# A change to a kernel

A Trainium2 kernel in raw Bass. Each change is traced through the code before it is run; then its result is given, and at the end why.

## The inputs

From the reference program:

~~~python
kernel_name = 'mk_seq_postln_d1_jaxref_r4_360aa1'
_drawn_inputs = setup_inputs
def setup_inputs(seed: int=0):
    np.random.seed(seed)
    _w = jnp.asarray
    def _L0_attn_setup():
        import math
        import jax, jax.numpy as jnp
        import numpy as np
        EPS_SUM = 1e-07
        EPS_NORM = 1e-12
        def _l2norm(x, axis):
            n = jnp.sqrt(jnp.sum(x * x, axis=axis, keepdims=True))
            return x / jnp.maximum(n, EPS_NORM)
        key = jax.random.key(seed)
        ks = jax.random.split(key, 5)
        b, N, C = (4, 1024, 256)
        x = jax.random.normal(ks[0], (b, N, C), dtype=jnp.float32)
        Wqkv = jax.random.normal(ks[1], (C, 3 * C), dtype=jnp.float32) / math.sqrt(C)
        bqkv = jax.random.normal(ks[2], (3 * C,), dtype=jnp.float32) * 0.01
        Wln = jax.random.normal(ks[3], (C, C), dtype=jnp.float32) / math.sqrt(C)
        bln = jax.random.normal(ks[4], (C,), dtype=jnp.float32) * 0.01
        return {'x': x, 'Wqkv': Wqkv, 'bqkv': bqkv, 'Wln': Wln, 'bln': bln}
    _L0_attn_in = _L0_attn_setup()
    def _L0_ffn_setup():
        import jax, jax.numpy as jnp
        import numpy as np
        B, S, D = (4, 1024, 256)
        E, H = (16, 128)
        key = jax.random.key(seed)
        k0, k1, k2, k3 = jax.random.split(key, 4)
        std = 1.0 / np.sqrt(D)
        input_tensor = jax.random.normal(k0, (B, S, D), dtype=jnp.float32)
        expert_sel = jax.random.normal(k1, (E, D), dtype=jnp.float32) * std
        keys = jax.random.normal(k2, (E, D, H), dtype=jnp.float32) * std
        values = jax.random.normal(k3, (E, H, D), dtype=jnp.float32) * (1.0 / np.sqrt(E * H))
        return {'input_tensor': input_tensor, 'expert_sel': expert_sel, 'keys': keys, 'values': values}
    _L0_ffn_in = _L0_ffn_setup()
    _d = {'L0_attn_x': _L0_attn_in['x'], 'L0_attn_Wqkv': _L0_attn_in['Wqkv'], 'L0_attn_bqkv': _L0_attn_in['bqkv'], 'L0_attn_Wln': _L0_attn_in['Wln'], 'L0_attn_bln': _L0_attn_in['bln'], 'L0_ffn_expert_sel': _L0_ffn_in['expert_sel'], 'L0_ffn_keys': _L0_ffn_in['keys'], 'L0_ffn_values': _L0_ffn_in['values']}
    _x0 = _d['L0_attn_x']
    _d['L0_attn_x'] = jax.random.normal(jax.random.fold_in(jax.random.key(seed), 1), (8, 1024, 256), dtype=_x0.dtype)
    del _x0
    return _d
def setup_inputs(seed=0):
    import zlib
    import numpy as np
    out = dict(_drawn_inputs(seed))
    spreads = {}
    factors = {'L0_attn_bln': 8.0}
    for name, (base, spread) in spreads.items():
        noise = np.random.default_rng([zlib.crc32(name.encode()), seed]).standard_normal(out[name].shape)
        drawn = base * np.exp(spread * noise) if base else spread * noise
        out[name] = jnp.asarray(drawn.astype(out[name].dtype))
    for name, factor in factors.items():
        out[name] = (out[name] * factor).astype(out[name].dtype)
    return out
~~~

## The kernel

This version passes the check below. Parts that the changes do not touch are left out, as marked.

~~~python
from contextlib import ExitStack
import concourse.bass as bass
from concourse import mybir
F32 = mybir.dt.float32
F32R = mybir.dt.float32r
ALU = mybir.AluOpType
ACT = mybir.ActivationFunctionType
AX_X = mybir.AxisListType.X
P = 128
B, N, C = 8, 1024, 256
E, H = 16, 128
M = C // P
T = N // P
GT = 4
GN = GT * P
G = T // GT
STEPS = G * E
LAG = 1
EPS_SUM = 1e-7
EPS_NORM = 1e-12
EPS_LN = 1e-5
LIFT = 2.0 ** 20
WPIECES = 8
WPIECE = 2 * M * E * H // WPIECES
PLAN = {
# ... lines 26 to 29 left out
    16: [("QK", 6), ("GG", 5)], 17: [("QK", 7)], 18: [("OT", 0), ("GG", 6)],
    19: [("OT", 1), ("GG", 7), ("KS", 0)], 21: [("QT", 0), ("KV", 0)], 22: [("QT", 1), ("Y", 0)],
    23: [("Y", 1), ("XT", 0)], 24: [("Y", 2), ("XT", 1)], 25: [("Y", 3), ("XT", 2)], 26: [("XT", 3)],
    28: [("LG", 0)],
}
RING_KINDS = ("QT", "Y", "XT", "LG", "OT", "KS", "KV")
SPLIT_XT = {4: 0, 8: 1}
SPLIT_X = {5: 0, 10: 1, 13: 2, 16: 3}
BIAS_X = {9: 0, 14: 1, 28: 2, 29: 3}
SCALE_Q = {19: (0,), 20: (1,), 21: (2, 3), 30: (4, 5), 31: (6, 7)}
FIRST_STEP = min(SPLIT_XT)
LAST_STEPS = 5
PIECE_STEPS = (6, 8, 10, 12, 14, 17, 19, 21)
def batch_offset(kind, a):
    if kind in ("Y", "XT"):
        return int(a < GT)
    if kind == "QT":
        return int(a < T // 4)
    if kind == "LG":
        return 1 - a
    return 1
def stages(it, s):
    out = []
    for kind, a in PLAN.get(s, ()):
        if kind == "OT":
            g = 0 if s >= E else -1
            if 0 <= G * it + g < G * B:
                out.append((kind, a, g))
        elif 0 <= it + batch_offset(kind, a) < B:
            out.append((kind, a, batch_offset(kind, a)))
    return out
def ring_uses():
    return [(it, s, kind, a, off) for it in range(-1, B + 1) for s in range(STEPS)
            if not (it < 0 and s < FIRST_STEP) for kind, a, off in stages(it, s) if kind in RING_KINDS]
RING = ring_uses()
RING_AT = {u[:4]: n for n, u in enumerate(RING)}
def build_program(nc, x, xT, wqk, wvT, wln, b_qk, b_v, b_ln, esel, keys, values, ident_in, out):
    with ExitStack() as ctx:
        def sb(name, shape, dt=F32):
            return ctx.enter_context(nc.sbuf_tensor(name, shape, dt))
        def bank(name):
            return ctx.enter_context(nc.psum_tensor(name, [P, 512], F32))
        def sem(name):
            return ctx.enter_context(nc.semaphore(name))
        keys_h, keys_l = sb("keys_h", [P, M, E, H], F32R), sb("keys_l", [P, M, E, H], F32R)
        vals_h, vals_l = sb("vals_h", [P, E, C], F32R), sb("vals_l", [P, E, C], F32R)
        wqk_h, wqk_l = sb("wqk_h", [P, M, 2 * C], F32R), sb("wqk_l", [P, M, 2 * C], F32R)
        wvl_h, wvl_l = sb("wvl_h", [P, M, C], F32R), sb("wvl_l", [P, M, C], F32R)
        esel_h, esel_l = sb("esel_h", [P, M, P], F32R), sb("esel_l", [P, M, P], F32R)
        qk_bias = sb("qk_bias", [P, 2 * C])
        bvl = sb("bvl", [P, C])
        out_bias = sb("out_bias", [P, C])
        ident = sb("ident", [P, P])
        ones = sb("ones", [P, P])
        eps_ln = sb("eps_ln", [P, 1])
        x_raw = sb("x_raw", [P, T, C])
        xT_raw = sb("xT_raw", [P, M, GN])
# ... lines 87 to 105 left out
        kvw = y
        x1 = sb("x1", [P, T, C])
        x1T_h, x1T_l = sb("x1T_h", [P, G, M, GN], F32R), sb("x1T_l", [P, G, M, GN], F32R)
        sel = sb("sel", [E, GN])
        sel_rows = sb("sel_rows", [P, E // 4, GN])
        sel_all = sb("sel_all", [P, 2, GN])
        gated = sb("gated", [P, GN])
        gated_h, gated_l = sb("gated_h", [P, 2, GN], F32R), sb("gated_l", [P, 2, GN], F32R)
        oT = sb("oT", [P, M, GN])
        z = sb("z", [P, 2, 2, C])
        z_stats, z_mv = sb("z_stats", [P, 2, 2, 6]), sb("z_mv", [P, 2, 2, 2])
        z_std, z_rstd = sb("z_std", [P, 2, 2]), sb("z_rstd", [P, 2, 2])
        w_stage = [t[:].rearrange("p a n -> p (a n)") for t in (oT, sel_all)]
        wqk_raw = x1[:, 0:4, :].rearrange("p (m a) c -> p m a c", m=M)
        wvT_raw, wln_raw = x1[:, 4:6, :], x1[:, 6:8, :]
        wqk_mean = sb("wqk_mean", [P, 6])
        bqk_raw = z[:, 0, :, :]
        bln_raw = z[:, 1, 0, :]
        bv_col = sb("bv_col", [P, M])
        bv_wide = y[:, 0].rearrange("p (m n) -> p m n", m=M)
        esel_raw = sb("esel_raw", [P, M, E])
        up_bank = [bank("up_bank0"), bank("up_bank1")]
        down_bank = [bank("down_bank0"), bank("down_bank1")]
        qk_bank, g_bank = bank("qk_bank"), bank("g_bank")
        ring_bank = [bank("ring_bank0"), bank("ring_bank1")]
        (w_qk_in, w_v_in, w_ln_in, bias_in, small_in) = map(sem, (
            "w_qk_in", "w_v_in", "w_ln_in", "bias_in", "small_in"))
        piece_in = [sem("piece_in0"), sem("piece_in1")]
        piece_hi, piece_lo = sem("piece_hi"), sem("piece_lo")
        setup_dve, means_made, setup_pe, setup_act, constants_set = map(sem, (
            "setup_dve", "means_made", "setup_pe", "setup_act", "constants_set"))
        x_in, xT_in = [sem("x_in0"), sem("x_in1")], sem("xT_in")
        xT_hi, xT_lo = sem("xT_hi"), sem("xT_lo")
# ... lines 139 to 154 left out
        logits_made, sel_made, rows_in = map(sem, ("logits_made", "sel_made", "rows_in"))
        sel_spread, up_made, gate_applied, gated_hi, gated_lo, down_made = map(sem, (
            "sel_spread", "up_made", "gate_applied", "gated_hi", "gated_lo", "down_made"))
        o_copied = sem("o_copied")
        (o_transposed, z_added, z_stated, z_aggregated, z_rooted, z_inverted, out_made) = map(sem, (
# ... lines 160 to 163 left out
        def tile(b, t):
            return b * T + (t + 1)
        def pair(b, p):
            return b * (T // 2) + (p + 1)
        def half(b, h):
            return b * G + (h + 1)
        def out_pair(it, goff, p):
            return it * (2 * G) + (goff * 2 + p + 1)
        def at_least(eng, sm, count):
            if not isinstance(count, int) or count > 0:
                eng.wait_ge(sm, count)
        def stand_at(eng, sm, count):
            at_least(eng, sm, count)
            if not isinstance(count, int):
                eng.sem_inc(stood, 1)
        def ring_place(it, s, kind, a):
            rep = it if isinstance(it, int) else 1
            n = RING_AT[(rep, s, kind, a)]
            if n < 2:
                return ring_bank[n % 2], None, 0
            pit, ps, pkind, pa, poff = RING[n - 2]
            b = it + (pit - rep) + poff
            if pkind == "OT":
                return ring_bank[n % 2], z_added, out_pair(it + (pit - rep), poff, pa)
            read = {"QT": lambda: (qT_lo, pair(b, pa)), "Y": lambda: (y_added, tile(b, pa)),
                    "XT": lambda: (x1T_lo, tile(b, pa)), "LG": lambda: (sel_made, half(b, pa)),
                    "KS": lambda: (cols_copied, b + 1), "KV": lambda: (kv_summed, b * M + M)}[pkind]()
            return (ring_bank[n % 2],) + read
        def ring_of(it, s, kind, a):
            rep = it if isinstance(it, int) else 1
            return ring_bank[RING_AT[(rep, s, kind, a)] % 2]
        def planned(it, s, kinds):
            return [(k, a, off) for k, a, off in stages(it if isinstance(it, int) else 1, s) if k in kinds]
        def has(it, off, lo=0):
            return not isinstance(it, int) or lo <= it + off < B
        def run(eng, step):
            for s in range(FIRST_STEP, STEPS):
                step(-1, s)
            for s in range(STEPS):
                step(0, s)
            with eng.Fori(1, B - 1) as it:
                for s in range(STEPS):
                    step(it, s)
            for s in range(STEPS):
                step(B - 1, s)
            for s in range(LAST_STEPS):
                step(B, s)
        def it_is(it, s, first):
            return isinstance(it, int) and it < 0 and s == first
        def step_exists(it, s, lag=0):
            return not isinstance(it, int) or 0 <= it * STEPS + s - lag < B * STEPS
        def step_no(it, s, lag=0):
            return it * STEPS + (s - lag)
        x_dram = x.rearrange("b (p t) c -> b p t c", t=T)
        out_dram = out.rearrange("b (p t) c -> b p t c", t=T)
        keys_flat = [keys_h[:].rearrange("p m e h -> p (m e h)"), keys_l[:].rearrange("p m e h -> p (m e h)")]
        vals_flat = [vals_h[:].rearrange("p e c -> p (e c)"), vals_l[:].rearrange("p e c -> p (e c)")]
        def piece(i, part):
            flat = keys_flat if i < WPIECES // 2 else vals_flat
            i %= WPIECES // 2
            return flat[part][:, i * WPIECE:(i + 1) * WPIECE]
        block = ctx.enter_context(nc.Block())
        @block.sync
        def _(sp):
            def load_half(it, h):
                at_least(sp, xT_lo, half(it + 1, h) - 1)
                sp.dma_start(xT_raw[:], xT[it + 1, :, h]).then_inc(xT_in, 16)
                at_least(sp, y_added, tile(it, GT * h + GT - 1))
                sp.dma_start(x_raw[:, GT * h:GT * h + GT],
                             x_dram[it + 1, :, GT * h:GT * h + GT]).then_inc(x_in[h], 16)
            def store_pair(it, goff, p):
                at_least(sp, out_made, 2 * out_pair(it, goff, p))
                g = goff % G
                b = it + (goff - g) // G
                t = GT * g + 2 * p
                sp.dma_start(out_dram[b, :, t:t + 2], z[:, p]).then_inc(stored[p], 16)
            def move_rows(it, off, g):
                stand_at(sp, sel_made, half(it + off, g))
                at_least(sp, sel_spread, (it + off) * STEPS + g * E)
                for j in range(4):
                    sp.dma_start(sel_rows[0:P:32, j], sel[j:E:4, :]).then_inc(rows_in, 16)
            sp.dma_start(xT_raw[:], xT[0, :, 0]).then_inc(xT_in, 16)
            sp.dma_start(wqk_raw, wqk).then_inc(w_qk_in, 16)
            sp.dma_start(bqk_raw, b_qk.partition_broadcast(P)).then_inc(bias_in, 16)
            sp.dma_start(x_raw[:, 0:GT], x_dram[0, :, 0:GT]).then_inc(x_in[0], 16)
            sp.dma_start(wvT_raw, wvT).then_inc(w_v_in, 16)
            sp.dma_start(wln_raw, wln).then_inc(w_ln_in, 16)
            for dst, src in ((bln_raw, b_ln.partition_broadcast(P)), (bv_col[:], b_v), (esel_raw[:], esel),
                             (ident[:], ident_in)):
                sp.dma_start(dst, src).then_inc(small_in, 16)
            load_half(-1, 1)
            for i in range(WPIECES):
                if i >= 2:
                    sp.wait_ge(piece_lo, i - 1)
                src = keys if i < WPIECES // 2 else values
                j = i % (WPIECES // 2)
                sp.dma_start(w_stage[i % 2], src[:, j * WPIECE:(j + 1) * WPIECE]).then_inc(piece_in[i % 2], 16)
            def step(it, s):
                if s == 0 and has(it, 1):
                    load_half(it, 0)
                if s == 7 and has(it, 1) and not (isinstance(it, int) and it < 0):
                    load_half(it, 1)
                for kind, a, off in planned(it, s, ("LG", "OT")):
                    if kind == "LG":
                        move_rows(it, off, a)
                    else:
                        store_pair(it, off, a)
            run(sp, step)
            for p in range(2):
                sp.wait_ge(stored[p], 16 * G * B)
        @block.gpsimd
        def _(pool):
            nc.gpsimd.memset(ones[:], 1.0).then_inc(constants_set, 1)
            nc.gpsimd.memset(eps_ln[:], EPS_LN).then_inc(constants_set, 1)
            nc.gpsimd.memset(esel_h[:].bitcast(F32), 0.0).then_inc(constants_set, 1)
            nc.gpsimd.memset(esel_l[:].bitcast(F32), 0.0).then_inc(constants_set, 1)
            for i in range(WPIECES):
                pool.wait_ge(piece_hi, i + 1)
                nc.gpsimd.tensor_tensor(piece(i, 1), w_stage[i % 2], piece(i, 0).bitcast(F32),
                                        ALU.subtract).then_inc(piece_lo, 1)
            def spread_group(grp):
                pool.wait_ge(rows_in, grp * 64 + 64)
                for e in range(E):
                    stand_at(pool, gate_applied, grp * E + (e - 1))
                    i, j = divmod(e, 4)
                    nc.gpsimd.partition_broadcast(sel_all[:, e % 2], sel_rows[32 * i:32 * i + 1, j],
                                                  P).then_inc(sel_spread, 1)
            pool.wait_ge(piece_lo, WPIECES)
            spread_group(0)
            with pool.Fori(1, B * G) as grp:
                spread_group(grp)
        @block.scalar
        def _(act):
            def copy(dst, src, **kw):
                return nc.scalar.activation(dst, src, ACT.Copy, **kw)
            def setup_hi():
                act.wait_ge(setup_dve, 3)
                copy(wqk_h[:], wqk_raw.rearrange("p m a c -> p m (a c)")).then_inc(setup_act, 1)
                act.wait_ge(setup_pe, 1)
                copy(wvl_h[:].rearrange("p m c -> p (m c)"), down_bank[0][:]).then_inc(setup_act, 1)
                act.wait_ge(constants_set, 4)
                act.wait_ge(small_in, 64)
                copy(esel_h[:, :, 0:E], esel_raw[:]).then_inc(setup_act, 1)
            def weights_hi(i):
                act.wait_ge(piece_in[i % 2], 16 * (i // 2 + 1))
                copy(piece(i, 0), w_stage[i % 2]).then_inc(piece_hi, 1)
            def split_hi(it, s):
                if s in SPLIT_XT and has(it, 1):
                    h = SPLIT_XT[s]
                    at_least(act, xT_in, (it + 1) * (16 * G) + 16 * (h + 1))
                    at_least(act, y_projected, tile(it, GT * h + GT - 1))
                    copy(xT_h[:, h], xT_raw[:]).then_inc(xT_hi, 1)
                if s in SPLIT_X and has(it, 1):
                    i = SPLIT_X[s]
                    at_least(act, x_in[i // 2], (it + 1) * 16 + 16)
                    at_least(act, g_added, tile(it + 1, 2 * i - 1))
                    copy(x_h[:], x_raw[:, 2 * i:2 * i + 2]).then_inc(x_hi, 1)
# ... lines 321 to 333 left out
            def k_normalised_hi(b, t):
                n = tile(b, t)
                act.wait_ge(k_scaled, n)
                at_least(act, g_added, n - 2)
                at_least(act, kv_projected, b)
                copy(k2_h[:, t % 2], k2[:, t % 2], scale=k_scale[:, t % 2:t % 2 + 1]).then_inc(k_hi, 1)
                at_least(act, k4_summed, n - 1)
                nc.scalar.activation(k4[:], k2[:, t % 2], ACT.Square,
                                     scale=k_scale[:, t % 2:t % 2 + 1]).then_inc(k_fourth, 1)
            def early(it, s):
                for kind, t, off in planned(it, s - 1, ("QK", "KS")):
                    if kind == "QK":
                        k_normalised_hi(it + off, t)
                        if t == T - 1:
                            act.wait_ge(q_lifted, it + off + 1)
                            nc.scalar.activation(q_root[:], q4_lifted[:], ACT.Sqrt).then_inc(q_rooted, 1)
                    else:
                        act.wait_ge(cols_copied, it + off + 1)
                        nc.scalar.activation(col_norm[:], col_sums[:, 0:M], ACT.Sqrt).then_inc(cols_rooted, 1)
            def late(it, s):
                for kind, a, off in planned(it, s, ("QK", "GG", "KV", "QT", "Y", "XT", "LG", "OT")):
                    b = it + off
                    if kind == "QK":
                        squares(b, a)
                    elif kind == "GG" and a == T - 1:
                        act.wait_ge(g_added, tile(b, a))
                        copy(gT_h[:].rearrange("p m c -> p (m c)"), g_bank[:]).then_inc(g_hi, 1)
# ... lines 361 to 391 left out
                                             bias=eps_ln[:]).then_inc(z_rooted, 1)
            def step(it, s):
                early(it, s)
                if step_exists(it, s):
                    f = step_no(it, s)
                    act.wait_ge(gate_applied, f + 1)
                    at_least(act, down_made, f - 1)
                    copy(gated_h[:, s % 2], gated[:]).then_inc(gated_hi, 1)
                late(it, s)
                split_hi(it, s)
                if it_is(it, s, 4):
                    setup_hi()
                if isinstance(it, int) and it < 0 and s in PIECE_STEPS:
                    weights_hi(PIECE_STEPS.index(s))
                if (s - LAG) % E == E - 1 and step_exists(it, s, LAG):
                    f = step_no(it, s, LAG)
                    grp = 2 * it + ((s - LAG) // E)
                    act.wait_ge(down_made, f + 1)
                    at_least(act, o_transposed, 2 * grp)
                    for m in range(M):
                        copy(oT[:, m], down_bank[m][:]).then_inc(o_copied, 1)
            run(act, step)
        @block.vector
        def _(dve):
            V = nc.vector
            dve.wait_ge(w_qk_in, 16)
            dve.wait_ge(bias_in, 16)
            V.tensor_reduce(wqk_mean[:, 0:4], wqk_raw.rearrange("p m a c -> p (m a) c"), AX_X,
                            ALU.add).then_inc(setup_dve, 1)
            V.tensor_reduce(wqk_mean[:, 4:6], bqk_raw, AX_X, ALU.add).then_inc(setup_dve, 1)
            dve.wait_ge(setup_dve, 2)
            wqk_flat = wqk_raw.rearrange("p m a c -> p (m a) c")
            V.tensor_scalar(wqk_mean[:], wqk_mean[:], 1.0 / C, None, ALU.mult).then_inc(means_made, 1)
            dve.wait_ge(means_made, 1)
            for i in range(4):
                last = V.tensor_scalar(wqk_flat[:, i], wqk_flat[:, i], wqk_mean[:, i:i + 1], None, ALU.subtract)
            last.then_inc(setup_dve, 1)
            for a in range(2):
                last = V.tensor_scalar(qk_bias[:, a * C:(a + 1) * C], bqk_raw[:, a], wqk_mean[:, 4 + a:5 + a],
                                       None, ALU.subtract)
            last.then_inc(setup_dve, 1)
            def setup_qk():
                dve.wait_ge(setup_act, 1)
                V.tensor_tensor(wqk_l[:], wqk_raw.rearrange("p m a c -> p m (a c)"), wqk_h[:].bitcast(F32),
                                ALU.subtract).then_inc(setup_dve, 1)
                dve.wait_ge(small_in, 64)
                dve.wait_ge(constants_set, 4)
                for m in range(M):
                    last = V.tensor_scalar(bv_wide[:, m], ones[:], bv_col[:, m:m + 1], None, ALU.mult)
                last.then_inc(setup_dve, 1)
                dve.wait_ge(setup_act, 2)
                V.tensor_tensor(wvl_l[:].rearrange("p m c -> p (m c)"), down_bank[0][:],
                                wvl_h[:].bitcast(F32).rearrange("p m c -> p (m c)"),
                                ALU.subtract).then_inc(setup_dve, 1)
            def setup_rest():
                dve.wait_ge(setup_pe, 2)
                V.tensor_copy(bvl[:], down_bank[1][:, 0:C]).then_inc(setup_dve, 1)
                dve.wait_ge(setup_dve, 8)
                V.tensor_tensor(out_bias[:], bvl[:], bln_raw, ALU.add).then_inc(setup_dve, 1)
                dve.wait_ge(setup_act, 3)
                V.tensor_tensor(esel_l[:, :, 0:E], esel_raw[:], esel_h[:, :, 0:E].bitcast(F32),
                                ALU.subtract).then_inc(setup_dve, 1)
                dve.wait_ge(setup_dve, 10)
            def split_lo(it, s):
                if s - 1 in SPLIT_XT and has(it, 1):
                    h = SPLIT_XT[s - 1]
                    dve.wait_ge(xT_hi, half(it + 1, h))
# ... lines 459 to 465 left out
                if s in BIAS_X and has(it, 1):
# ... lines 467 to 469 left out
                    V.tensor_tensor(pair_x, pair_x, out_bias[:].unsqueeze(1).broadcast_to((P, 2, C)),
                                    ALU.add).then_inc(x_biased, 1)
            def layer_norm(dst, src, mv, rstd):
                return V.tensor_scalar(dst, src, mv[:, 0:1], rstd, ALU.subtract, ALU.mult)
            def early(it, s):
# ... lines 475 to 534 left out
            def late(it, s):
# ... lines 536 to 539 left out
                for kind, a, off in planned(it, s - 1, ("QK",)):
# ... lines 541 to 546 left out
                    if a == 0:
                        at_least(dve, cols_summed, it + off)
                        V.tensor_scalar(k2_total[:], k2[:, p], k_scale[:, p:p + 1], None,
                                        ALU.mult).then_inc(k_summed, 1)
                    else:
                        dve.wait_ge(k_summed, n - 1)
                        V.scalar_tensor_tensor(out=k2_total[:], in0=k2[:, p], scalar=k_scale[:, p:p + 1],
                                               in1=k2_total[:], op0=ALU.mult, op1=ALU.add).then_inc(k_summed, 1)
                    dve.wait_ge(k_fourth, n)
                    if a == 0:
                        V.tensor_copy(k4_total[:], k4[:]).then_inc(k4_summed, 1)
                    else:
                        dve.wait_ge(k4_summed, n - 1)
                        V.tensor_tensor(k4_total[:], k4_total[:], k4[:], ALU.add).then_inc(k4_summed, 1)
# ... lines 561 to 567 left out
                for kind, a, off in planned(it, s, ("KS", "KV", "Y", "OT")):
# ... lines 569 to 585 left out
                        dve.wait_ge(x_biased, pair(b, a // 2))
                        V.tensor_tensor(y[:, a % 2], ring_of(it, s, kind, a)[:, 0:C], x_raw[:, a],
                                        ALU.add).then_inc(y_added, 1)
                        dve.wait_ge(y_added, n)
                        V.bn_stats(y_stats[:, a % 2], y[:, a % 2]).then_inc(y_stated, 1)
                        stand_at(dve, y_stated, n)
                        V.bn_aggr(y_mv[:, a % 2], y_stats[:, a % 2]).then_inc(y_aggregated, 1)
                    elif kind == "OT":
                        n = out_pair(it, off, a)
                        t = GT * (off % G) + 2 * a
                        dve.wait_ge(o_transposed, n)
                        at_least(dve, stored[a], it * (16 * G) + off * 16)
                        V.tensor_tensor(z[:, a].rearrange("p t c -> p (t c)"), ring_of(it, s, kind, a)[:],
                                        x1[:, t:t + 2].rearrange("p t c -> p (t c)"),
                                        ALU.add).then_inc(z_added, 1)
                        dve.wait_ge(z_added, n)
                        for i in range(2):
                            V.bn_stats(z_stats[:, a, i], z[:, a, i]).then_inc(z_stated, 1)
                        for i in range(2):
                            stand_at(dve, z_stated, 2 * n - 1 + i)
                            V.bn_aggr(z_mv[:, a, i], z_stats[:, a, i]).then_inc(z_aggregated, 1)
                if s in SCALE_Q and has(it, 1):
                    for t in SCALE_Q[s]:
                        dve.wait_ge(q_scale_set, it + 2)
                        V.tensor_scalar(q2[:, t], q2[:, t], q_scale[:, t:t + 1], LIFT, ALU.mult,
                                        ALU.mult).then_inc(q_scaled, 1)
            def step(it, s):
                early(it, s)
                if it_is(it, s, 9):
                    setup_rest()
                split_lo(it, s)
                if it_is(it, s, 5):
                    setup_qk()
                if step_exists(it, s):
                    f = step_no(it, s)
                    dve.wait_ge(up_made, f + 1)
                    dve.wait_ge(sel_spread, f + 1)
                    at_least(dve, gated_lo, f)
                    V.scalar_tensor_tensor(out=gated[:], in0=up_bank[s % 2][:], scalar=0.0,
                                           in1=sel_all[:, s % 2], op0=ALU.max,
                                           op1=ALU.mult).then_inc(gate_applied, 1)
                late(it, s)
                if step_exists(it, s):
                    dve.wait_ge(gated_hi, f + 1)
                    V.tensor_tensor(gated_l[:, s % 2], gated[:],
                                    gated_h[:, s % 2].bitcast(F32), ALU.subtract).then_inc(gated_lo, 1)
            run(dve, step)
        @block.tensor
        def _(pe):
            mm = nc.tensor.matmul
            def product(dst, pairs, start, stop=True, **kw):
                n = 3 * len(pairs)
                i = 0
                for (lh, ll), (rh, rl) in pairs:
                    for lhs, rhs in ((lh, rh), (lh, rl), (ll, rh)):
                        last = mm(dst, lhs, rhs, start=start and i == 0, stop=stop and i == n - 1, **kw)
                        i += 1
                return last
            def both(hi, lo, *index):
                return hi[index], lo[index]
            pe.wait_ge(w_v_in, 16)
            pe.wait_ge(w_ln_in, 16)
            for c in range(M):
                for m in range(M):
                    last = mm(down_bank[0][:, c * C:(c + 1) * C], wvT_raw[:, m, c * P:(c + 1) * P], wln_raw[:, m],
                              start=(m == 0), stop=(m == M - 1))
            last.then_inc(setup_pe, 1)
            pe.wait_ge(setup_dve, 5)
            ALL = slice(None)
            def layer1(it, s):
                for kind, a, off in planned(it, s, ("QK", "GG", "KS", "KV", "QT", "Y", "XT", "LG", "OT")):
# ... lines 657 to 661 left out
                    if kind == "QK":
                        h, i = divmod(a, GT)
                        pe.wait_ge(xT_lo, half(b, h))
                        at_least(pe, qk_biased, tile(b, a) - 1)
                        product(qk_bank[:], [(both(xT_h, xT_l, ALL, h, m, slice(i * P, (i + 1) * P)),
                                              both(wqk_h, wqk_l, ALL, m, ALL)) for m in range(M)],
                                start=True).then_inc(qk_projected, 1)
                    elif kind == "GG":
                        pe.wait_ge(k_lo, tile(b, a))
                        pe.wait_ge(x_lo, pair(b, a // 2))
                        if a == 0:
                            at_least(pe, g_lo, b)
# ... lines 674 to 680 left out
                    elif kind == "KS":
                        pe.wait_ge(k_summed, tile(b, T - 1))
                        pe.wait_ge(k4_summed, tile(b, T - 1))
                        for i, total in enumerate((k4_total, k2_total)):
                            for m in range(M):
# ... lines 686 to 689 left out
                    elif kind == "KV":
                        pe.wait_ge(g_lo, b + 1)
                        for c in range(M):
                            last = product(bk[:, c * C:(c + 1) * C],
                                           [(both(gT_h, gT_l, ALL, m, slice(c * P, (c + 1) * P)),
                                             both(wvl_h, wvl_l, ALL, m, ALL)) for m in range(M)], start=True)
                        last.then_inc(kv_projected, 1)
                    elif kind == "QT":
                        pe.wait_ge(q_scaled, tile(b, 2 * a + 1))
                        for i in range(2):
                            for m in range(M):
# ... lines 701 to 704 left out
                    elif kind == "Y":
                        h, i = divmod(a, GT)
                        pe.wait_ge(qT_lo, pair(b, a // 2))
                        pe.wait_ge(kv_lo, b * M + M)
                        product(bk[:, 0:C],
                                [(both(xT_h, xT_l, ALL, h, m, slice(i * P, (i + 1) * P)),
                                  both(wvl_h, wvl_l, ALL, m, ALL)) for m in range(M)] +
                                [(both(qT_h, qT_l, ALL, (a // 2) % 2, a % 2, m, ALL),
                                  both(kvw_h, kvw_l, ALL, m, ALL)) for m in range(M)],
                                start=True).then_inc(y_projected, 1)
                    elif kind == "XT":
                        pe.wait_ge(x1_made, tile(b, a))
                        for m in range(M):
                            last = nc.tensor.transpose(bk[:, m * P:(m + 1) * P], x1[:, a, m * P:(m + 1) * P],
                                                       ident[:])
                        last.then_inc(x1_transposed, 1)
                    elif kind == "LG":
                        pe.wait_ge(x1T_lo, tile(b, GT * a + GT - 1))
                        product(bk[:], [(both(esel_h, esel_l, ALL, m, ALL), both(x1T_h, x1T_l, ALL, a, m, ALL))
                                        for m in range(M)], start=True).then_inc(logits_made, 1)
                    elif kind == "OT":
                        n = out_pair(it, off, a)
                        pe.wait_ge(o_copied, n - a - 1 + M)
                        for i in range(2):
                            for m in range(M):
                                j = (i * M + m) * P
                                t = 2 * a + i
                                last = nc.tensor.transpose(bk[:, j:j + P], oT[:, m, t * P:(t + 1) * P], ident[:])
                        last.then_inc(o_transposed, 1)
            def step(it, s):
                if step_exists(it, s):
                    g, e = divmod(s, E)
                    f = step_no(it, s)
                    if e == 0:
                        pe.wait_ge(x1T_lo, tile(it, GT * g + GT - 1))
                        if isinstance(it, int) and it == 0 and g == 0:
                            pe.wait_ge(piece_lo, WPIECES)
                    at_least(pe, gate_applied, f - 1)
                    product(up_bank[s % 2][:], [(both(keys_h, keys_l, ALL, m, e, ALL),
                                                 both(x1T_h, x1T_l, ALL, g, m, ALL)) for m in range(M)],
                            start=True).then_inc(up_made, 1)
                layer1(it, s)
                if it_is(it, s, 7):
                    pe.wait_ge(setup_dve, 6)
                    for m in range(M):
                        last = mm(down_bank[1][:, 0:C], bv_wide[:, m], wln_raw[:, m], start=(m == 0),
                                  stop=(m == M - 1))
                    last.then_inc(setup_pe, 1)
                if it_is(it, s, 20):
                    pe.wait_ge(setup_dve, 10)
                if step_exists(it, s, LAG):
                    e = (s - LAG) % E
                    f = step_no(it, s, LAG)
                    grp = 2 * it + (s - LAG) // E
                    pe.wait_ge(gated_lo, f + 1)
                    if e == 0:
                        at_least(pe, o_copied, M * grp)
                    for c in range(M):
                        r = (s - LAG) % 2
                        last = product(down_bank[c][:], [(both(vals_h, vals_l, ALL, e, slice(c * P, (c + 1) * P)),
                                                          both(gated_h, gated_l, ALL, r, ALL))],
                                       start=(e == 0), stop=(e == E - 1))
                    last.then_inc(down_made, 1)
            run(pe, step)
def kernel(**inputs):
    import numpy as np
    import concourse.bacc as bacc
    from concourse.bass_utils import run_bass_kernel_spmd
    def given(name):
        return np.asarray(inputs["L0_" + name])
    def chunked(w):
        return w.reshape(-1, P, w.shape[-1]).transpose(1, 0, 2)
    x = given("attn_x")
    w = given("attn_Wqkv")
    b = given("attn_bqkv")
    arrays = {
        "x": x,
        "xT": x.reshape(B, P, G, GT, M, P).transpose(0, 5, 2, 4, 3, 1).reshape(B, P, G, M, GN),
        "wqk": chunked(w[:, 0:2 * C]).reshape(P, M, 2, C),
        "wvT": chunked(w[:, 2 * C:].T),
        "wln": chunked(given("attn_Wln")),
        "b_qk": b[0:2 * C].reshape(2, C),
        "b_v": b[2 * C:].reshape(M, P).T,
        "b_ln": given("attn_bln"),
        "esel": chunked(given("ffn_expert_sel").T),
        "keys": given("ffn_keys").reshape(E, M, P, H).transpose(2, 1, 0, 3).reshape(P, M * E * H),
        "values": given("ffn_values").transpose(1, 0, 2).reshape(P, E * C),
        "ident": np.eye(P, dtype=np.float32),
    }
    arrays = {name: np.ascontiguousarray(a) for name, a in arrays.items()}
    nc = bacc.Bacc("TRN2", target_bir_lowering=False, num_devices=1)
    aps = [nc.dram_tensor("in_" + name, a.shape, mybir.dt.from_np(a.dtype), kind="ExternalInput").ap()
           for name, a in arrays.items()]
    out = nc.dram_tensor("out", (B, N, C), F32, kind="ExternalOutput").ap()
    build_program(nc, *aps, out)
    r = run_bass_kernel_spmd(nc, [{"in_" + name: a for name, a in arrays.items()}], core_ids=[0])
    return r.results[0]["out"]
~~~

## The check

Each version is built for the chip and then run in the instruction-level simulator with its race detector on. The run must end, and the outputs must be finite and agree with the reference within bounds. A version can fail by a data race, a semaphore race, a deadlock, NaN or inf, wrong values, a read of memory that it has not written, or a refusal by the build. The simulator fills memory that was never written with NaN and refuses most reads of bytes that still belong to an earlier tile. The race detector takes semaphore waits and drains, with what follows from them, as order. Queue order serves between TensorE's matmuls and transposes, except in the row-tile case below; on another engine it does not order a compute instruction's write after an earlier compute instruction's read, whatever the distance. It also counts as data races, when nothing orders them, two engines on one PSUM bank and 32-partition quadrant, reads included; two matmuls from different row tiles of one tiling mode into one bank and quadrant; and two Pool instructions in which different Q7 cores both read or both write the same 16 partitions, the cores being counted from each operand's start partition. A wait on an engine's compute instruction covers its earlier compute instructions. Most reads of SBUF or PSUM bytes last written under another tensor's name are refused, padding included.

## Change 1, to the kernel above

~~~diff
--- before.py
+++ after.py
@@ -39,7 +39,8 @@
 SCALE_Q = {19: (0,), 20: (1,), 21: (2, 3), 30: (4, 5), 31: (6, 7)}
 FIRST_STEP = min(SPLIT_XT)
 LAST_STEPS = 5
-PIECE_STEPS = (6, 8, 10, 12, 14, 17, 19, 21)
+PIECE_STEPS = ((-1, 9), (-1, 12), (-1, 15), (-1, 17), (0, 1), (0, 3), (0, 5), (0, 7))
+PIECE_LOADS = ((-1, 15), (-1, 16), (-1, 18), (-1, 19), (0, 2), (0, 3))
 def batch_offset(kind, a):
     if kind in ("Y", "XT"):
         return int(a < GT)
@@ -71,7 +72,7 @@
             return ctx.enter_context(nc.psum_tensor(name, [P, 512], F32))
         def sem(name):
             return ctx.enter_context(nc.semaphore(name))
-        keys_h, keys_l = sb("keys_h", [P, M, E, H], F32R), sb("keys_l", [P, M, E, H], F32R)
+        keys_h, keys_l = sb("keys_h", [P, E, M, H], F32R), sb("keys_l", [P, E, M, H], F32R)
         vals_h, vals_l = sb("vals_h", [P, E, C], F32R), sb("vals_l", [P, E, C], F32R)
         wqk_h, wqk_l = sb("wqk_h", [P, M, 2 * C], F32R), sb("wqk_l", [P, M, 2 * C], F32R)
         wvl_h, wvl_l = sb("wvl_h", [P, M, C], F32R), sb("wvl_l", [P, M, C], F32R)
@@ -115,12 +116,12 @@
         z = sb("z", [P, 2, 2, C])
         z_stats, z_mv = sb("z_stats", [P, 2, 2, 6]), sb("z_mv", [P, 2, 2, 2])
         z_std, z_rstd = sb("z_std", [P, 2, 2]), sb("z_rstd", [P, 2, 2])
-        w_stage = [t[:].rearrange("p a n -> p (a n)") for t in (oT, sel_all)]
+        w_stage = [oT[:].rearrange("p a n -> p (a n)"), z[:].rearrange("p a t c -> p (a t c)")]
         wqk_raw = x1[:, 0:4, :].rearrange("p (m a) c -> p m a c", m=M)
         wvT_raw, wln_raw = x1[:, 4:6, :], x1[:, 6:8, :]
         wqk_mean = sb("wqk_mean", [P, 6])
-        bqk_raw = z[:, 0, :, :]
-        bln_raw = z[:, 1, 0, :]
+        bqk_raw = sel_all[:, 0].rearrange("p (a c) -> p a c", a=2)
+        bln_raw = y[:, 1]
         bv_col = sb("bv_col", [P, M])
         bv_wide = y[:, 0].rearrange("p (m n) -> p m n", m=M)
         esel_raw = sb("esel_raw", [P, M, E])
@@ -216,12 +217,13 @@
             return it * STEPS + (s - lag)
         x_dram = x.rearrange("b (p t) c -> b p t c", t=T)
         out_dram = out.rearrange("b (p t) c -> b p t c", t=T)
-        keys_flat = [keys_h[:].rearrange("p m e h -> p (m e h)"), keys_l[:].rearrange("p m e h -> p (m e h)")]
+        keys_flat = [keys_h[:].rearrange("p e m h -> p (e m h)"), keys_l[:].rearrange("p e m h -> p (e m h)")]
         vals_flat = [vals_h[:].rearrange("p e c -> p (e c)"), vals_l[:].rearrange("p e c -> p (e c)")]
         def piece(i, part):
-            flat = keys_flat if i < WPIECES // 2 else vals_flat
-            i %= WPIECES // 2
-            return flat[part][:, i * WPIECE:(i + 1) * WPIECE]
+            flat = (keys_flat, vals_flat)[i % 2]
+            return flat[part][:, (i // 2) * WPIECE:(i // 2 + 1) * WPIECE]
+        def first_group(it, g):
+            return isinstance(it, int) and it == 0 and g == 0
         block = ctx.enter_context(nc.Block())
         @block.sync
         def _(sp):
@@ -231,6 +233,10 @@
                 at_least(sp, y_added, tile(it, GT * h + GT - 1))
                 sp.dma_start(x_raw[:, GT * h:GT * h + GT],
                              x_dram[it + 1, :, GT * h:GT * h + GT]).then_inc(x_in[h], 16)
+            def load_piece(i):
+                src = (keys, values)[i % 2]
+                sp.dma_start(w_stage[i % 2], src[:, (i // 2) * WPIECE:(i // 2 + 1) * WPIECE]
+                             ).then_inc(piece_in[i % 2], 16)
             def store_pair(it, goff, p):
                 at_least(sp, out_made, 2 * out_pair(it, goff, p))
                 g = goff % G
@@ -252,13 +258,13 @@
                              (ident[:], ident_in)):
                 sp.dma_start(dst, src).then_inc(small_in, 16)
             load_half(-1, 1)
-            for i in range(WPIECES):
-                if i >= 2:
+            for i in range(2):
+                load_piece(i)
+            def step(it, s):
+                if isinstance(it, int) and (it, s) in PIECE_LOADS:
+                    i = 2 + PIECE_LOADS.index((it, s))
                     sp.wait_ge(piece_lo, i - 1)
-                src = keys if i < WPIECES // 2 else values
-                j = i % (WPIECES // 2)
-                sp.dma_start(w_stage[i % 2], src[:, j * WPIECE:(j + 1) * WPIECE]).then_inc(piece_in[i % 2], 16)
-            def step(it, s):
+                    load_piece(i)
                 if s == 0 and has(it, 1):
                     load_half(it, 0)
                 if s == 7 and has(it, 1) and not (isinstance(it, int) and it < 0):
@@ -277,10 +283,13 @@
             nc.gpsimd.memset(eps_ln[:], EPS_LN).then_inc(constants_set, 1)
             nc.gpsimd.memset(esel_h[:].bitcast(F32), 0.0).then_inc(constants_set, 1)
             nc.gpsimd.memset(esel_l[:].bitcast(F32), 0.0).then_inc(constants_set, 1)
-            for i in range(WPIECES):
+            def weights_lo(i):
                 pool.wait_ge(piece_hi, i + 1)
                 nc.gpsimd.tensor_tensor(piece(i, 1), w_stage[i % 2], piece(i, 0).bitcast(F32),
                                         ALU.subtract).then_inc(piece_lo, 1)
+            for i in range(WPIECES):
+                if PIECE_STEPS[i][0] < 0:
+                    weights_lo(i)
             def spread_group(grp):
                 pool.wait_ge(rows_in, grp * 64 + 64)
                 for e in range(E):
@@ -288,7 +297,12 @@
                     i, j = divmod(e, 4)
                     nc.gpsimd.partition_broadcast(sel_all[:, e % 2], sel_rows[32 * i:32 * i + 1, j],
                                                   P).then_inc(sel_spread, 1)
-            pool.wait_ge(piece_lo, WPIECES)
+                    if isinstance(grp, int) and grp == 0 and (0, e - 2) in PIECE_STEPS:
+                        i = PIECE_STEPS.index((0, e - 2))
+                        pool.wait_ge(sel_spread, e + 1)
+                        weights_lo(i)
+                        pool.wait_ge(piece_lo, i + 1)
+            pool.wait_ge(setup_dve, 4)
             spread_group(0)
             with pool.Fori(1, B * G) as grp:
                 spread_group(grp)
@@ -401,13 +415,15 @@
                 split_hi(it, s)
                 if it_is(it, s, 4):
                     setup_hi()
-                if isinstance(it, int) and it < 0 and s in PIECE_STEPS:
-                    weights_hi(PIECE_STEPS.index(s))
+                if isinstance(it, int) and (it, s) in PIECE_STEPS:
+                    weights_hi(PIECE_STEPS.index((it, s)))
                 if (s - LAG) % E == E - 1 and step_exists(it, s, LAG):
                     f = step_no(it, s, LAG)
                     grp = 2 * it + ((s - LAG) // E)
                     act.wait_ge(down_made, f + 1)
                     at_least(act, o_transposed, 2 * grp)
+                    if first_group(it, (s - LAG) // E):
+                        act.wait_ge(piece_lo, WPIECES)
                     for m in range(M):
                         copy(oT[:, m], down_bank[m][:]).then_inc(o_copied, 1)
             run(act, step)
@@ -595,6 +611,8 @@
                         t = GT * (off % G) + 2 * a
                         dve.wait_ge(o_transposed, n)
                         at_least(dve, stored[a], it * (16 * G) + off * 16)
+                        if isinstance(it, int) and it == 0:
+                            dve.wait_ge(piece_lo, WPIECES)
                         V.tensor_tensor(z[:, a].rearrange("p t c -> p (t c)"), ring_of(it, s, kind, a)[:],
                                         x1[:, t:t + 2].rearrange("p t c -> p (t c)"),
                                         ALU.add).then_inc(z_added, 1)
@@ -737,10 +755,10 @@
                     f = step_no(it, s)
                     if e == 0:
                         pe.wait_ge(x1T_lo, tile(it, GT * g + GT - 1))
-                        if isinstance(it, int) and it == 0 and g == 0:
-                            pe.wait_ge(piece_lo, WPIECES)
+                    if first_group(it, g) and e % (E // 4) == 0:
+                        pe.wait_ge(piece_lo, 2 * (e // 4) + 1)
                     at_least(pe, gate_applied, f - 1)
-                    product(up_bank[s % 2][:], [(both(keys_h, keys_l, ALL, m, e, ALL),
+                    product(up_bank[s % 2][:], [(both(keys_h, keys_l, ALL, e, m, ALL),
                                                  both(x1T_h, x1T_l, ALL, g, m, ALL)) for m in range(M)],
                             start=True).then_inc(up_made, 1)
                 layer1(it, s)
@@ -757,6 +775,8 @@
                     f = step_no(it, s, LAG)
                     grp = 2 * it + (s - LAG) // E
                     pe.wait_ge(gated_lo, f + 1)
+                    if first_group(it, (s - LAG) // E) and e % (E // 4) == 0:
+                        pe.wait_ge(piece_lo, 2 * (e // 4) + 2)
                     if e == 0:
                         at_least(pe, o_copied, M * grp)
                     for c in range(M):
@@ -787,7 +807,7 @@
         "b_v": b[2 * C:].reshape(M, P).T,
         "b_ln": given("attn_bln"),
         "esel": chunked(given("ffn_expert_sel").T),
-        "keys": given("ffn_keys").reshape(E, M, P, H).transpose(2, 1, 0, 3).reshape(P, M * E * H),
+        "keys": given("ffn_keys").reshape(E, M, P, H).transpose(2, 0, 1, 3).reshape(P, E * M * H),
         "values": given("ffn_values").transpose(1, 0, 2).reshape(P, E * C),
         "ident": np.eye(P, dtype=np.float32),
     }
~~~

### Trace

1. The diff, in order.
 - `PIECE_STEPS` becomes (it, s) pairs, and `PIECE_LOADS` is new: loads 2 to 7 at (-1,15), (-1,16), (-1,18), (-1,19), (0,2), (0,3).
 - `keys_h`/`keys_l` become [P, E, M, H].
 - `w_stage[1]` moves from `sel_all` to `z`; `bqk_raw` moves to `sel_all[:, 0]`, `bln_raw` to `y[:, 1]`.
 - `keys_flat` and `piece` are re-indexed, even pieces being keys and odd ones values; `first_group` is new.
 - SP: `load_piece`, two loads up front and six inside `step`.
 - Pool: `weights_lo`, four pieces up front and four inside group 0. The wait `piece_lo` 8 goes and `setup_dve` 4 comes.
 - ACT: `weights_hi` at the new steps, and a `piece_lo` 8 wait before the first `oT` copies.
 - DVE: a `piece_lo` 8 wait before the `z` add at it 0.
 - PE: per-quarter `piece_lo` waits, and keys indexed `e, m`.
 - Host: the keys transpose.

2. Shapes. WPIECE = 2·2·16·128/8 = 1024 floats. `oT` holds 2·512 and `z` holds 2·2·256, both 1024. One expert of keys is M·H = 256 floats, so keys piece j holds experts 4j to 4j+3; values likewise, with C = 256. The host gives (E,M,P,H).transpose(2,0,1,3) = (P,E,M,H), matching the tile. `both(keys_h, keys_l, ALL, e, m, ALL)` yields [P, H], as before. `sel_all[:, 0]` is 512 floats, split into 2 × 256, which fits `b_qk`. `y[:, 1]` is 256 wide, since `bv_wide` splits `y[:, 0]` into 2 × 128. No buffer grows.

3. Does PE read weights before they exist? Keys piece j has i = 2j and is finished at `piece_lo` 2j+1. Up waits `2 * (e // 4) + 1`: 1, 3, 5, 7 at e = 0, 4, 8, 12. Values piece j has i = 2j+1 and is finished at 2j+2. Down waits 2, 4, 6, 8. With s = 1, (s-LAG)//E is 0 and e is 0; with s = 16 it is still 0; with s = 17 it is 1, when 8 has already been waited for. At s = 0 `step_exists(0, 0, 1)` is false. Pool waited for `piece_hi` i+1 before each lo part, so the hi part is covered too.

4. Staging reuse. Load i waits `piece_lo` i-1, which means piece i-2 has been subtracted; Pool had itself waited for ACT's read of it. Load 2 on `oT` waits 1, load 7 on `z` waits 6. ACT waits `piece_in[i % 2]` at 16·(i//2+1), with only one load in flight per semaphore, so no partial count from a second DMA can fill it. The Trainium skill, on why a DMA increments by 16, warns of exactly such sharing; it does not arise here.

5. When do `oT` and `z` take their real data? ACT first copies to `oT` at (0,16), behind `act.wait_ge(piece_lo, WPIECES)`. The first `z` add: OT at s < 16 of it 0 gives g = -1, rejected by `0 <= G * it + g`; OT 0 at (0,18) is first, behind `dve.wait_ge(piece_lo, WPIECES)`. The up-front load 1 into `z` meets no reader of `z`, since both bias arrays moved out. Names stay `z` and `oT`, so no read crosses a tensor name.

6. `bqk_raw` in `sel_all[:, 0]`. The DMA lands at `bias_in` 16, which DVE waits for. DVE reads it in the reduce (count 2) and in both `qk_bias` subtractions (count 4). Pool's first broadcast overwrites it after `pool.wait_ge(setup_dve, 4)`, and a wait covers earlier instructions of that engine. The increments come from DVE alone, so no other increment can meet it.

7. `bln_raw` in `y[:, 1]`. The fourfold `small_in` 64 includes it, and DVE waits for that at (-1,5). The `out_bias` add reads it at (-1,9) with count 9; `dve.wait_ge(setup_dve, 10)` follows, so a later DVE write is ordered after the read. Is `y` written earlier, as `kvw` or as Y? KV is at step 21 and Y 0 at 22. PE itself waits `setup_dve` 10 at (-1,20), before KV, so an ACT write fed by that bank would be ordered too. `bv_wide` is the other half, `y[:, 0]`. Lines 87 to 105 are left out; a further alias there cannot be seen.

8. Setup progress. SP issues loads 0 and 1 after `load_half(-1, 1)`, whose `xT_lo` 1 comes at (-1,5). ACT hi 0 at (-1,9) → Pool lo 0 → load 2; hi 1 at (-1,12) → load 3; hi 2 at (-1,15) needs load 2, available; hi 3 at (-1,17) needs load 3; loads 4 and 5 wait 3 and 4. SP reaches LG 0 at (-1,28) afterwards.

9. Can group 0 lock? Pool lo 4 follows the broadcast for e = 3 (`gate_applied` 2) and needs hi 4 at ACT (0,1), also `gate_applied` 2; load 4 is long issued. lo 5 follows e = 5, hi 5 at (0,3). Load 6 waits `piece_lo` 5, load 7 waits 6. lo 6 follows e = 7 with hi 6 at (0,5); lo 7 follows e = 9 with hi 7 at (0,7). While Pool holds after e = 7, gates up to e = 7 can run, and ACT at step 5 needs only gate 5. PE at (0,8) needs 5, at (0,12) needs 7: both reachable.

10. Could SP be stuck before loads 6 and 7? `load_half(0, 0)` waits `xT_lo` 2 and `y_added` 4, met in it -1. `move_rows` for LG 1 waits `sel_spread` 16 and would block the loads if it stood at or before step 2. Its step is in left-out lines 26 to 29. However, q tiles 6 and 7 are scaled only at step 31, and QT 3, Y 6 and 7, XT and LG 1 all follow from them in the next iteration, which makes so early a step implausible. `load_half(0, 1)` at step 7 waits `xT_lo` 3 from DVE step 5, and the loads precede it.

11. Pool cores. The Trainium skill's GPSIMD reference warns that consecutive Pool instructions are no barrier between Q7 cores. A broadcast reads `sel_rows` from partition 32·i through core 0, while a subtraction reads it through core 2i. Before each interleaved subtraction stands `pool.wait_ge(sel_spread, e + 1)` and after it `pool.wait_ge(piece_lo, i + 1)`. Is lo 3 ordered before group 0 now that the wait for 8 is gone? `rows_in` 64 comes from DMAs that SP issues after waiting `piece_lo` 4 at (-1,19). Ordered by that chain.

12. Engine legality: Pool subtractions read and write SBUF only, ACT copies read SBUF, and `z` is contiguous. `isinstance` guards keep tuple lookups out of the dynamic loops; in the Fori, `grp` is not an int.

13. Weighing. No fault appears in the printed lines. The riskiest new access is Pool's first broadcast over `bqk_raw` together with lo 3 still possibly running; `setup_dve` 4 and the SP wait at (-1,19) close it. The residue is hidden aliases and the unseen step of LG 1. The forecast is a pass.

Verdict before the run: it passes the check (chance of passing: 88 in 100).

### Result

The version passed the check.

## Why change 1 passed

A near version failed with a data race:

~~~text
RaceCondition: Serialization hazard (Pool instruction with Q7 core 2 reading SBUF partitions 32-47 then Pool instruction with Q7 core 0 reading SBUF partitions 32-47): the earlier instruction is Pool instruction #20 and engine Pool is only synchronized with Pool instructions through #17 when the current instruction issues; two Q7 cores both reading, or both writing, the same 16 SBUF partitions at the same time can corrupt data and hang the Pool engine (seen on trn2 hardware). Make the Pool engine wait for the earlier instruction's completion before it issues the current one.
Earlier instruction:
[cut]
~~~

From that version to this one:

~~~diff
--- before.py
+++ after.py
@@ -299,5 +299,8 @@
                                                   P).then_inc(sel_spread, 1)
                     if isinstance(grp, int) and grp == 0 and (0, e - 2) in PIECE_STEPS:
-                        weights_lo(PIECE_STEPS.index((0, e - 2)))
+                        i = PIECE_STEPS.index((0, e - 2))
+                        pool.wait_ge(sel_spread, e + 1)
+                        weights_lo(i)
+                        pool.wait_ge(piece_lo, i + 1)
             pool.wait_ge(setup_dve, 4)
             spread_group(0)
~~~

The place most likely to break is Pool's group 0, where `weights_lo(i)` now sits between broadcasts. The subtraction's operands start at partition 0, so core 2 reads partitions 32-47. The broadcast reads `sel_rows[32 * i:32 * i + 1, j]`; for e = 4 to 7 its start partition is 32, so core 0 reads 32-47.

The near version had neither added wait. Its message names core 2 reading 32-47, then core 0 reading the same. The pair is likely piece 4's subtraction (placed after the broadcast of e = 3) and the broadcast of e = 4. `gate_applied` and an earlier `rows_in` do not show that this subtraction has finished.

`pool.wait_ge(piece_lo, i + 1)` makes Pool wait for it. `pool.wait_ge(sel_spread, e + 1)` closes the opposite order: after e = 5, core 0 has read 32-47 and core 2 of piece 5's subtraction reads it next. No run removes only one of the two waits (not run).

The deciding rule comes from the message: two Q7 cores must not both read the same 16 partitions unless Pool waits for the earlier instruction. The GPSIMD page supports the ground, that consecutive Pool instructions are no barrier between cores.

Before group 0, the wait on `rows_in` orders piece 3's subtraction, since SP waits `piece_lo` 4 for load 5 before it moves the rows.

On a chip. No chip run of this version is shown, and a pass in the simulator leaves that open.

The trace in hindsight. The forecast was right. Step 11 decided it: it set core 0 of the broadcast against core 2·i of the subtraction, quoted both added waits, and found the chain through `piece_lo` 4 at (-1,19) that orders piece 3 before group 0. 

Step 10 rested on left-out lines: the step of LG 1 was called implausible as early as step 2, not shown. Step 7 left open an alias in left-out lines. The pass settles in the simulator that neither breaks this version. Step 13 ranked the first broadcast as riskiest, while the near run failed at a pair inside group 0, likely after e = 3.

To carry over. When a full-width Pool instruction is moved between Pool instructions whose operands start at another partition, count the Q7 cores from each operand's start and look for a Pool wait on completion both before and after the moved instruction.
